# A change to a kernel

A Trainium2 kernel in raw Bass. Each change is traced through the code before it is run; then its result is given, and at the end why.

## The inputs

From the reference program:

~~~python
kernel_name = 'mk_gnn_resnorm_d4_gnn_r64_be6ec7'
~~~

The reference program's inputs, by name, type and shape:

~~~text
x: float32 [50000, 128]
src: int32 [12500]
dst: int32 [12500]
edge_attr_128: float32 [12500, 128]
edge_type_8: int32 [12500]
L0_gnn_W1: float32 [384, 128]
L0_gnn_b1: float32 [128]
L0_gnn_W2: float32 [128, 128]
L0_gnn_b2: float32 [128]
L0_gnn_U1: float32 [256, 128]
L0_gnn_ub1: float32 [128]
L0_gnn_U2: float32 [128, 128]
L0_gnn_ub2: float32 [128]
L0_gnn_gamma: float32 [128]
L0_gnn_beta: float32 [128]
L1_gnn_W: float32 [128, 256]
L1_gnn_b: float32 [128]
L2_gnn_W_rel: float32 [8, 128, 128]
L2_gnn_W_self_w: float32 [128, 128]
L2_gnn_W_self_b: float32 [128]
L3_gnn_W1: float32 [256, 128]
L3_gnn_b1: float32 [128]
L3_gnn_W2: float32 [128, 1]
L3_gnn_b2: float32 [1]
L3_gnn_Wl: float32 [128, 128]
L3_gnn_bl: float32 [128]
~~~

## The kernel

This version passes the check below. Parts that the changes do not touch are left out, as marked.

~~~python
import concourse.bass as bass
from concourse import mybir
from contextlib import ExitStack
F32, BF16, I32, U32 = mybir.dt.float32, mybir.dt.bfloat16, mybir.dt.int32, mybir.dt.uint32
ALU = mybir.AluOpType
ACT = mybir.ActivationFunctionType
N, E, D, R = 50000, 12500, 128, 8
P, T = 125, 4
B = P * T
G = E // B
AW = 132
SINK = B
# ... lines 13 to 15 left out
def nth(amount, g, par):
    return (g - par) * (amount // 2) + amount
# ... lines 18 to 24 left out
class Banks:
    def __init__(self, m, products, read):
        self.m, self.K, self.read = m, products, read
    def bank(self, k):
        return self.m.pm[k % 3]
    def free(self, eng, g, k):
        before = k - 3 if k > 2 else max(range(k, self.K, 3)) - self.K
        if not (isinstance(g, int) and self.K * g + before < 0):
            eng.wait_ge(self.read, self.K * g + before + 1)
# ... lines 34 to 148 left out
class Dedupe:
    def __init__(self, nc, m, sb, sem, lead, width):
        self.nc, self.m, self.lead, self.width = nc, m, lead, width
        self.krow = [sb(f"krow{i}", [P, B], I32) for i in range(2)]
        self.key = sb("key", [P, T])
        self.same = sb("same", [P, T, B], BF16)
# ... lines 155 to 158 left out
        if lead:
# ... lines 160 to 163 left out
            self.off_done, self.lidx_done = sem("off_done"), sem("lidx_done")
    def dve_same(self, dve, g, par, ids):
        nc, m = self.nc, self.m
        if self.lead:
            dve.wait_ge(self.lidx_done, g)
        dve.wait_ge(self.same_done, g)
        nc.vector.tensor_copy(self.key[:, :], ids).then_inc(self.key_done, 1)
        dve.wait_ge(self.key_done, g + 1)
        dve.wait_ge(self.sum_mm, g)
        for j in range(T):
            last = nc.vector.tensor_scalar(self.same[:, j, :], self.krow[par][:, :], self.key[:, j:j + 1], None,
                                           ALU.is_equal)
        last.then_inc(self.same_done, 1)
        if self.lead:
            dve.wait_ge(self.same_done, g + 1)
            dve.wait_ge(self.cnt_mm, g)
            for j in range(T):
                last = nc.vector.tensor_tensor(self.early[:, j, :], self.same[:, j, j * P:(j + 1) * P],
                                               m.before[:, :], ALU.mult)
            last.then_inc(self.early_done, 1)
    def pe_count(self, pe, g):
        nc, m = self.nc, self.m
        pe.wait_ge(self.early_done, g + 1)
        pe.wait_ge(self.lidx_done, g)
        for i in range(T):
            for j in range(i + 1):
                lhs = self.early[:, i, :] if i == j else self.same[:, j, i * P:(i + 1) * P]
                last = nc.tensor.matmul(m.pz[0:P, i:i + 1], lhs, m.onesb[0:P, 0:1], start=(j == 0), stop=(j == i))
        last.then_inc(self.cnt_mm, 1)
    def dve_lead(self, dve, g, par, stored, summed):
        nc, m = self.nc, self.m
        dve.wait_ge(self.lidx_done, g)
# ... lines 196 to 203 left out
        dve.wait_ge(stored, nth(16, g, par) - 16)
        if not (isinstance(g, int) and g < 2):
            dve.wait_ge(summed, 64 * (g - 1))
        nc.vector.tensor_copy(self.lidx[par][:, :], self.off[:, :]).then_inc(self.lidx_done, 1)
# ... lines 208 to 217 left out
    def pe_sum(self, pe, g, msg):
# ... lines 219 to 223 left out
        for i in range(T):
            for j in range(T):
                for n, x in enumerate(parts):
                    last = nc.tensor.matmul(m.pa[i // 2][0:P, (i % 2) * AW:(i % 2) * AW + w],
                                            self.same[:, j, i * P:(i + 1) * P], x[:, j, :],
# ... lines 229 to 244 left out
def edges_mlp(nc, m, a):
    with ExitStack() as ctx:
        sb, sem, pool_sem = allocate(nc, m, ctx, "p0")
        ids = [sb(f"ids{i}", [P, 2 * T], I32) for i in range(2)]
# ... lines 249 to 256 left out
        ids_in = [sem(f"ids_in{i}") for i in range(2)]
# ... lines 258 to 266 left out
        mm_done, mm_read = sem("mm_done"), sem("mm_read")
        exp_done, ln_done, low_done, prepared = sem("exp_done"), sem("ln_done"), sem("low_done"), sem("prepared")
        sp_began, pool_began = sem("sp_began"), sem("pool_began")
        dd = Dedupe(nc, m, sb, sem, lead=True, width=AW)
# ... lines 271 to 273 left out
        banks = Banks(m, K, mm_read)
# ... lines 275 to 280 left out
        def _(sp):
            def until(signal, value):
                sp.wait_ge(signal, value)
                settled(sp, sp_began)
            def load(g, par):
                until(src_in[par], nth(64, g, par) - 64)
                until(dst_in[par], nth(64, g, par) - 64)
                if not (isinstance(g, int) and g < 2):
                    until(dd.same_done, g - 1)
                    until(t_done, J * (g - 1))
                sp.dma_start(ids[par][:, 0:T], src_v[bass.ds(g, 1), :, :].rearrange("g p t -> (g p) t"),
                             allow_slow_non_contiguous=True).then_inc(ids_in[par], 16)
                sp.dma_start(ids[par][:, T:2 * T], dst_v[bass.ds(g, 1), :, :].rearrange("g p t -> (g p) t"),
                             allow_slow_non_contiguous=True).then_inc(ids_in[par], 16)
                sp.dma_start(dd.krow[par][:, :], a["src"][bass.ds(B * g, B)].partition_broadcast(P)
                             ).then_inc(ids_in[par], 16)
                sp.dma_start(ea[par][:, :, :], ea_v[bass.ds(g, 1), :, :, :].rearrange("g p t n -> (g p) t n")).then_inc(ea_in[par], 16)
# ... lines 298 to 304 stand in the diff
                             gx[par][:, :, :].rearrange("p t n -> p (t n)")).then_inc(x_stored[par], 16)
# ... lines 306 to 311 stand in the diff
                until(dd.lidx_done, g + 1)
                sp.dma_start(m.lead[0][bass.ds(g, 1), :, :].rearrange("g p n -> (g p) n"),
                             dd.lidx[par][:, :].bitcast(I32)).then_inc(lead_stored[par], 16)
            load(0, 0)
            load(1, 1)
            for g in range(G):
                sp.dma_start(zero_v[0][g], m.zero[0:P, :]).then_inc(cleared, 16)
            for t in m.table:
                sp.dma_start(t[N:N + SINK, :].rearrange("(p r) n -> p (r n)", p=P),
# ... lines 321 to 333 stand in the diff
                sp.wait_ge(lead_stored[par], 16 * n)
            sp.wait_ge(cleared_next, 16 * G)
        @block.gpsimd
        def _(pool):
            clear_spent(pool, m)
            def gather(g, par):
                pool.wait_ge(ids_in[par], nth(48, g, par))
                pool.wait_ge(x_stored[par], nth(16, g, par) - 16)
                if not (isinstance(g, int) and g < 2):
                    pool.wait_ge(t_done, J * (g - 1))
                settled(pool, pool_began)
                for s, got in ((0, src_in), (1, dst_in)):
                    for j in range(T):
                        k = T * s + j
                        pool.indirect_dma_start(out=gx[par][:, k, :], out_offset=None, in_=a["x"][:, :],
                                                in_offset=index(ids[par][:, k:k + 1].bitcast(U32))
                                                ).then_inc(got[par], 16)
            def scatter(g, par):
                pool.wait_ge(dd.lidx_done, g + 1)
                pool.wait_ge(dd.sum_copied, 2 * (g + 1))
                pool.wait_ge(summed, 64 * g)
                settled(pool, pool_began)
                for j in range(T):
                    pool.indirect_dma_start(out=m.table[0][:, :], out_offset=index(dd.lidx[par][:, j:j + 1]),
                                            in_=out[par][:, j, :], in_offset=None, compute_op=ALU.add
                                            ).then_inc(summed, 16)
# ... lines 360 to 382 stand in the diff
            def turn(g, par, k, tiles):
                pe.wait_ge(t_copied, J * g + k + 1)
                bank = m.pt[(par * J + k) % 2]
                for j in range(T):
                    last = nc.tensor.transpose(bank[:, j * P:(j + 1) * P], tiles(j), m.ident[0:P, 0:P])
                last.then_inc(t_done, 1)
# ... lines 389 to 394 left out
            def node_output(g, par, q):
                k = [k for k in NODE if NODE[k] == q][0]
                pe.wait_ge(mm_read, K * g + k + 1)
# ... lines 398 to 400 left out
            def step(g, par):
                pe.wait_ge(dx_in[par], nth(32, g, par))
                pe.wait_ge(src_in[par], nth(64, g, par))
                turn(g, par, 0, lambda j: gx[par][:, j, :])
                pe.wait_ge(dst_in[par], nth(64, g, par))
                turn(g, par, 1, lambda j: gx[par][:, T + j, :])
                pe.wait_ge(ea_in[par], nth(16, g, par))
                turn(g, par, 2, lambda j: ea[par][:, j, :])
                turn(g, par, 3, lambda j: dx[par][:, j, :])
# ... lines 410 to 415 left out
                turn(g, par, 4, lambda j: dx[par][:, T + j, :])
                node_hidden(g, 1)
                turn(g, par, 5, lambda j: dx[par][:, 2 * T + j, :])
                node_hidden(g, 2)
                turn(g, par, 6, lambda j: dx[par][:, 3 * T + j, :])
                if not (isinstance(g, int) and g == 0):
                    dd.pe_sum(pe, g - 1, msg[:, :, :])
                node_hidden(g, 3)
                pe.wait_ge(mm_read, K * g + 0 + 1)
# ... lines 425 to 433 left out
                dd.pe_count(pe, g)
# ... lines 435 to 437 left out
            dd.pe_sum(pe, G - 1, msg[:, :, :])
        @block.scalar
        def _(act):
# ... lines 441 to 450 left out
            def sums(g, par):
                if not (isinstance(g, int) and g < 2):
                    act.wait_ge(summed, 64 * (g - 1))
                dd.act_sum(act, g, out[par])
            def step(g, par):
# ... lines 456 to 458 left out
                act.wait_ge(h_stored[par], nth(64, g, par) - 64)
# ... lines 460 to 464 left out
                if not (isinstance(g, int) and g == 0):
# ... lines 466 to 471 left out
        def _(dve):
# ... lines 473 to 475 left out
            def finish(g, k, buf, bias):
                dve.wait_ge(ln_done, 5 * g + HID[k] + 1)
                dve_softplus(nc, dve, low_done, 5 * g + HID[k] + 1, banks.bank(k)[:, 0:B], buf, bias
                             ).then_inc(mm_read, 1)
            def step(g, par):
# ... lines 481 to 485 left out
                dve.wait_ge(dd.sum_mm, g)
                nc.vector.tensor_copy(msg[:, :, 0:D], banks.bank(4)[0:P, :].rearrange("p (t n) -> p t n", t=T)
                                      ).then_inc(mm_read, 1)
                dve.wait_ge(ids_in[par], nth(48, g, par))
                dd.dve_same(dve, g, par, ids[par][:, 0:T])
                finish(g, 5, dhid[par][3][:, :], m.b_ub1)
                for q in range(Q):
                    if q == 3:
                        dd.dve_lead(dve, g, par, lead_stored[par], summed)
                    dve.wait_ge(mm_done, K * g + 7 + q)
                    nc.vector.bn_stats(m.stats[:, bass.ds(Q * g + q, 1), :].rearrange("p a b -> p (a b)"),
                                       banks.bank(6 + q)[:, 0:B]).then_inc(mm_read, 1)
            each_step(dve, step)
def nodes_mlp(nc, m, a):
    with ExitStack() as ctx:
        sb, sem, pool_sem = allocate(nc, m, ctx, "p1")
        ids = [sb(f"ids{i}", [P, 2 * T], I32) for i in range(2)]
# ... lines 503 to 510 left out
        ids_in = [sem(f"ids_in{i}") for i in range(2)]
# ... lines 512 to 517 left out
        mm_done, mm_read = sem("mm_done"), sem("mm_read")
# ... lines 519 to 528 left out
        def _(sp):
            def until(signal, value):
                sp.wait_ge(signal, value)
                settled(sp, sp_began)
            def load(g, par):
                if not (isinstance(g, int) and g < 2):
                    until(ga_in[par], nth(128, g, par) - 128)
                    until(t_done, J * (g - 1))
                sp.dma_start(ids[par][:, 0:T], src_v[bass.ds(g, 1), :, :].rearrange("g p t -> (g p) t"),
                             allow_slow_non_contiguous=True).then_inc(ids_in[par], 16)
                sp.dma_start(ids[par][:, T:2 * T], dst_v[bass.ds(g, 1), :, :].rearrange("g p t -> (g p) t"),
                             allow_slow_non_contiguous=True).then_inc(ids_in[par], 16)
                sp.dma_start(xs[par][:, :, :].rearrange("p t n -> p (t n)"),
                             m.state[0][bass.ds(g, 1), :, :].rearrange("g p n -> (g p) n")).then_inc(xs_in[par], 16)
            def store(g, par):
                sp.dma_start(zero_v[bass.ds(g, 1), :, :].rearrange("g p n -> (g p) n"),
                             m.zero[0:P, :]).then_inc(cleared_next, 16)
                until(deg_done, g + 1)
                sp.dma_start(m.degree[bass.ds(g, 1), :, :].rearrange("g p n -> (g p) n"),
                             deg[par][:, :]).then_inc(deg_stored[par], 16)
                for e, k in ((0, 1), (1, 2)):
                    until(mm_read, K * g + k + 1)
                    sp.dma_start(m.slot_hidden[bass.ds(2 * g + e, 1), :, :].rearrange("g p n -> (g p) n"),
                                 h1[par][e][:, :]).then_inc(h_stored[par], 16)
# ... lines 553 to 568 left out
        def _(pool):
            clear_spent(pool, m)
            def step(g, par):
                pool.wait_ge(ids_in[par], nth(32, g, par))
# ... lines 573 to 576 left out
                for k in range(2 * T):
                    pool.indirect_dma_start(out=ga[par][:, k, :], out_offset=None, in_=m.table[0][:, :],
                                            in_offset=index(ids[par][:, k:k + 1].bitcast(U32))).then_inc(ga_in[par], 16)
            def squares(g):
                pool.wait_ge(mm_read, K * g + 5)
# ... lines 582 to 595 left out
        def _(pe):
            def turn(g, k, tiles):
                pe.wait_ge(t_copied, J * g + k + 1)
                for j in range(T):
                    last = nc.tensor.transpose(m.pt[k % 2][:, j * P:(j + 1) * P], tiles(j), m.ident[0:P, 0:P])
                last.then_inc(t_done, 1)
# ... lines 602 to 607 left out
            def output(g, k, hid):
                pe.wait_ge(mm_read, K * g + k - 3 + 1)
# ... lines 610 to 623 left out
            def step(g, par):
                pe.wait_ge(xs_in[par], nth(16, g, par))
                turn(g, 0, lambda j: xs[par][:, j, :])
                pe.wait_ge(ga_in[par], nth(128, g, par))
# ... lines 628 to 643 left out
        def _(act):
# ... lines 645 to 653 left out
            def step(g, par):
# ... lines 655 to 657 left out
                act.wait_ge(h_stored[par], nth(32, g, par) - 32)
# ... lines 659 to 664 left out
        def _(dve):
            def finish(g, k, buf):
                dve.wait_ge(ln_done, 3 * g + k + 1)
                dve_softplus(nc, dve, low_done, 3 * g + k + 1, banks.bank(k)[:, 0:B], buf, m.b_ub1).then_inc(mm_read, 1)
# ... lines 669 to 672 left out
            def step(g, par):
                dve.wait_ge(ga_in[par], nth(128, g, par))
                dve.wait_ge(deg_stored[par], nth(16, g, par) - 16)
# ... lines 676 to 678 left out
                if not (isinstance(g, int) and g == 0):
# ... lines 680 to 686 left out
                nc.vector.tensor_copy(base[:, :, :], u0).then_inc(mm_read, 1)
                dve.wait_ge(mm_done, K * g + 5)
                dve.wait_ge(mm_read, K * g + 4)
                nc.vector.tensor_tensor(diff[:, :, :], u1, base[:, :, :], ALU.subtract).then_inc(diff_done, 1)
                nc.vector.tensor_tensor(both[:, :, :], u1, base[:, :, :], ALU.add).then_inc(mm_read, 1)
# ... lines 692 to 753 left out
def layers(nc, m, a, phase, out):
    plan = dense_plan(phase)
    S = len(plan)
    with ExitStack() as ctx:
        sb, sem, pool_sem = allocate(nc, m, ctx, f"l{phase}")
        ends = [("end", e) for e in range(2)]
        nodes = [("node", s, l) for s in range(S) for l in (3, 2, 1, 0)]
        if S == 2:
            units = [ends[0]] + nodes[0:4] + [ends[1]] + nodes[4:8]
        elif S == 1:
            units = ends + nodes
        else:
            units = ends
        U = len(units)
        def turns_of(u):
            if u[0] == "node":
# ... lines 770 to 776 stand in the diff
        order += [("turn", t) for t in turns_of(units[0])]
        for n, u in enumerate(units):
            if n + 1 < U:
                order += [("turn", t) for t in turns_of(units[n + 1])]
            order += [("y", u)]
# ... lines 782 to 789 stand in the diff
                        order += late.pop(0)
        order += [("norm", units[-1])]
        for piece in late:
            order += piece
        jobs = [t for kind, *t in order if kind == "turn"]
        jobs = [t[0] for t in jobs]
        prods = [p[1] if p[0] == "y" else p for p in order if p[0] in ("y", "rel", "z")]
        J, K = max(len(jobs), 1), len(prods)
        normed = [p[1] for p in order if p[0] == "norm"]
        ids = [sb(f"ids{i}", [P, 2 * T], I32) for i in range(2)]
# ... lines 800 to 804 left out
        if phase in (2, 4):
# ... lines 806 to 823 left out
        st, mv = sb("st", [P, U, T, 6]), sb("mv", [P, U, T, 2])
        logv, rstd, bias = (sb(x, [P, U, T]) for x in ("logv", "rstd", "bias"))
        width = D if phase == 1 else AW
        ids_in = [sem(f"ids_in{i}") for i in range(2)]
# ... lines 828 to 831 left out
        nx_in = [sem(f"nx_in{i}") for i in range(2)] if S else None
        n_stored = [sem(f"n_stored{i}") for i in range(2)] if S else None
# ... lines 834 to 837 left out
        mm_done, mm_read = sem("mm_done"), sem("mm_read")
        st_done, mv_done, log_done, rstd_done, x_done = (sem(x) for x in ("st_done", "mv_done", "log_done",
                                                                          "rstd_done", "x_done"))
        pre_part, pre_done, y_part = (sem(x) for x in ("pre_part", "pre_done", "y_part"))
        msg_done, msg_part = sem("msg_done"), sem("msg_part")
# ... lines 843 to 845 left out
        dd = Dedupe(nc, m, sb, sem, lead=(phase == 2), width=width) if phase < 4 else None
        banks = Banks(m, K, mm_read)
# ... lines 848 to 851 left out
        IDS = {1: 48, 2: 64, 3: 48, 4: 32}[phase]
# ... lines 853 to 857 left out
        def x_of(u, par):
            if u[0] == "end":
# ... lines 860 to 863 left out
        def layer_of(u):
            return phase - 1 if u[0] == "end" else u[2]
        def message(par):
            return xo[par][:, T:2 * T, :] if phase == 1 else msg[:, :, :]
        def count(seq, item, g):
            return len(seq) * g + seq.index(item) + 1
        def read(item, g):
            return K * g + prods.index(item) + 1 if item in prods else J * g + jobs.index(item) + 3
        def bank_of(item):
            return banks.bank(prods.index(item))
        def nodes_wait(eng, g, par, u):
            p = slot_par(u[1], par)
            if S == 2:
                eng.wait_ge(nx_in[p], 32 * (g + 1))
            else:
                eng.wait_ge(nx_in[p], nth(32, g, par))
        block = ctx.enter_context(nc.Block())
        @block.sync
        def _(sp):
            def until(signal, value):
                sp.wait_ge(signal, value)
                settled(sp, sp_began)
            def whole(t, g):
                return t[bass.ds(g, 1), :, :].rearrange("g p n -> (g p) n")
            def flat(t):
# ... lines 889 to 896 stand in the diff
                sp.dma_start(ids[par][:, T:2 * T], dst_v[bass.ds(g, 1), :, :].rearrange("g p t -> (g p) t"),
                             allow_slow_non_contiguous=True).then_inc(ids_in[par], 16)
                if phase < 4:
                    keys = a["dst" if phase == 2 else "src"]
                    sp.dma_start(dd.krow[par][:, :], keys[bass.ds(B * g, B)].partition_broadcast(P)
                                 ).then_inc(ids_in[par], 16)
                if phase == 2:
                    sp.dma_start(kinds[par][:, :], kind_v[bass.ds(g, 1), :, :].rearrange("g p t -> (g p) t"),
                             allow_slow_non_contiguous=True).then_inc(ids_in[par], 16)
                sp.dma_start(flat(xs[par][:, :, :]), whole(m.state[phase - 1], g)).then_inc(xs_in[par], 16)
                if phase in (2, 4):
                    sp.dma_start(deg[par][:, :], whole(m.degree, g)).then_inc(xs_in[par], 16)
                if phase == 1:
                    for e in range(2):
                        sp.dma_start(hs[par][e][:, :], whole(m.slot_hidden, 2 * g + e)).then_inc(xs_in[par], 16)
            def load_rows(g, par):
                if phase == 2:
                    return
                if not (isinstance(g, int) and g < 2):
                    until(summed, (128 if phase == 4 else 64) * (g - 1))
                for e in range(2 if phase == 4 else 1):
                    sp.dma_start(rows[par][:, T * e:T * (e + 1)], whole(m.lead[e], g)).then_inc(rows_in[par], 16)
# ... lines 919 to 922 left out
            def store_nodes(g, s, par):
                if phase == 1:
                    at = (g - 2, 1) if s == 0 else (g - 1, 0)
                elif isinstance(g, int) and g < 3:
                    at = {2: ((G - 2, 1), (G - 1, 0), (G - 1, 1)), 3: tuple((G - 3 + i, 2) for i in range(3))}[phase][g]
                else:
                    at = (g - 3, phase)
                until(x_done, count(normed, ("node", s, 3), g))
                if phase > 1 or not (isinstance(g, int) and (g < 1 or (g < 2 and s == 0))):
                    p = slot_par(s, par)
                    sp.dma_start(whole(oq[at[1]], at[0]), flat(m.xb[4][1 - p][:, :, :])).then_inc(n_stored[p], 16)
# ... lines 934 to 954 stand in the diff
            load(0, 0)
            load(1, 1)
            load_rows(0, 0)
            load_rows(1, 1)
            for g in range(ahead if S else 0):
                for s in range(S):
                    load_nodes(g, s, g % 2)
            def one(g, par):
                nodes_next = ahead if S and g + ahead < G else None
# ... lines 964 to 966 left out
            with sp.Fori(4, G - 3, 2) as g:
                step(g, 0, ahead if S else None, True)
                step(g + 1, 1, ahead if S else None, True)
# ... lines 970 to 976 left out
            for p in range(2 if S else 0):
                sp.wait_ge(n_stored[p], 16 * sum(slot_par(s, g % 2) == p for g in range(G) for s in range(S)))
            if phase == 1:
                sp.wait_ge(cleared_next, 16 * G)
        @block.gpsimd
        def _(pool):
            clear_spent(pool, m)
# ... lines 984 to 990 stand in the diff
                                            in_offset=index(ids[par][:, k:k + 1].bitcast(U32))).then_inc(ga_in[par], 16)
            def scatter(g, par):
                pool.wait_ge(dd.sum_copied, 2 * (g + 1))
                if phase == 2:
                    pool.wait_ge(dd.lidx_done, g + 1)
                else:
                    pool.wait_ge(rows_in[par], nth(ROWS, g, par))
                pool.wait_ge(summed, 64 * g)
                settled(pool, pool_began)
                for j in range(T):
                    at = dd.lidx[par][:, j:j + 1] if phase == 2 else rows[par][:, j:j + 1].bitcast(U32)
# ... lines 1002 to 1008 stand in the diff
                for k in range(T * e, T * e + T):
                    pool.indirect_dma_start(out=out[:, :], out_offset=index(rows[par][:, k:k + 1].bitcast(U32)),
                                            in_=xo[par][:, k, :], in_offset=None, bounds_check=N - 1,
# ... lines 1012 to 1046 stand in the diff
                pool.wait_ge(summed, 128 * G)
            else:
                split(G - 1, 0)
                scatter(G - 1, 0)
                pool.wait_ge(summed, 64 * G)
        @block.tensor
        def _(pe):
            def turn(g, par, job):
                kind, u = job
                if kind == "msg":
                    pe.wait_ge(x_done, count(normed, ("end", u), g))
                    tiles = xo[par][:, T * u:T * (u + 1), :]
                elif kind == "sum":
                    pe.wait_ge(pre_done, g + 1)
                    tiles = ga[par][:, T * u[1]:T * (u[1] + 1), 0:D]
                elif kind == "emb":
                    pe.wait_ge(pre_done, g + 1)
                    tiles = emb[:, T * u[1]:T * (u[1] + 1), :]
                else:
                    if u[0] == "end":
                        pe.wait_ge(xs_in[par], nth(XS, g, par))
                    elif u[1] == 0:
                        pe.wait_ge(x_done, U * g)
                    else:
                        pe.wait_ge(x_done, count(normed, ("node", 0, u[2] - 1), g))
                    tiles = x_of(u, par)[0]
                pe.wait_ge(t_copied, J * g + jobs.index(job) + 1)
                bank = m.pt[(par * J + jobs.index(job)) % 2]
                for j in range(T):
                    last = nc.tensor.transpose(bank[:, j * P:(j + 1) * P], tiles[:, j, :], m.ident[0:P, 0:P])
                last.then_inc(t_done, 1)
# ... lines 1078 to 1080 left out
            def y(g, par, u):
                l = layer_of(u)
                if l == 0:
                    if u[0] == "end":
                        pe.wait_ge(xs_in[par], nth(XS, g, par))
# ... lines 1086 to 1090 left out
                else:
                    w = {1: m.l1w[:, 0, :], 2: m.l2w[:, :], 3: m.wl[:, :]}[l]
                    pairs = [(xT[t], m.l1w[:, 1, :] if t[0] == "sum" else w) for t in turns_of(u)]
                    pe.wait_ge(t_copied, read(turns_of(u)[-1], g))
# ... lines 1095 to 1100 left out
                                                start=False, stop=(i == len(pairs) - 1 and j == T - 1))
                last.then_inc(mm_done, 1)
            def step(g, par):
                for kind, *arg in order:
                    if kind == "turn":
# ... lines 1106 to 1112 stand in the diff
                    elif kind == "rel":
                        j, h = arg
                        pe.wait_ge(t_copied, read(("msg", 0), g))
                        bank = product(g, ("rel", j, h))
                        nc.tensor.matmul(bank[0:P, :], xT[("msg", 0)][:, j * P:(j + 1) * P],
                                         m.wrel[:, 4 * h:4 * h + 4, :].rearrange("p r n -> p (r n)"),
                                         start=True, stop=True).then_inc(mm_done, 1)
                    elif kind == "z":
                        pe.wait_ge(t_copied, read(("msg", 1), g))
# ... lines 1122 to 1126 left out
                    elif kind == "logit":
                        pe.wait_ge(mm_read, read(("z",), g))
# ... lines 1129 to 1134 left out
            if phase < 4:
                dd.pe_sum(pe, G - 1, message(0))
        @block.scalar
        def _(act):
            nc.scalar.preload_act_table_set(TABLES)
            act.sem_inc(t_copied, 2)
            def step(g, par):
                for kind, *arg in order:
                    if kind == "turn":
# ... lines 1144 to 1147 left out
                    elif kind == "stat":
                        n = units.index(arg[0])
                        act.wait_ge(mv_done, U * g + n + 1)
                        nc.scalar.activation(logv[:, n, :], mv[:, n, :, 1], ACT.Ln, bias=m.eps[0:P, :]).then_inc(log_done, 1)
                        act.wait_ge(log_done, U * g + n + 1)
                        nc.scalar.activation(rstd[:, n, :], logv[:, n, :], ACT.Exp, scale=-0.5).then_inc(rstd_done, 1)
                    elif kind == "norm":
                        u, n = arg[0], units.index(arg[0])
                        o = x_of(u, par)[1]
                        act.wait_ge(bias_done, U * g + n + 1)
# ... lines 1158 to 1160 left out
                        last.then_inc(x_done, 1)
                    elif kind == "logit":
                        act.wait_ge(gate_arg, g + 1)
                        nc.scalar.activation(gate[:, :], gate[:, :], ACT.Exp, scale=-1.0).then_inc(gate_exp, 1)
                    elif kind == "sum" and not (isinstance(g, int) and g == 0):
                        copy_sums(g - 1, 1 - par)
            def copy_sums(g, par):
                if not (isinstance(g, int) and g < 2):
                    act.wait_ge(summed, 64 * (g - 1))
                dd.act_sum(act, g, sums[par])
# ... lines 1171 to 1177 left out
        def _(dve):
            if phase in (2, 3):
                nc.vector.memset(msg[:, :, D:AW], 0.0).then_inc(msg_part, 1)
                dve.wait_ge(msg_part, 1)
            if phase == 2:
                nc.vector.memset(msg[:, :, D:D + 1], 1.0).then_inc(msg_part, 1)
                dve.wait_ge(msg_part, 2)
            def tile(t, u, j):
                return t[:, T * u[1] + j, :]
            def prepare(g, par):
# ... lines 1188 to 1196 left out
                dve.wait_ge(ga_in[par], nth(128, g, par))
                if phase in (2, 4):
                    dve.wait_ge(xs_in[par], nth(XS, g, par))
# ... lines 1200 to 1207 left out
                elif phase == 3:
# ... lines 1209 to 1211 left out
                elif phase == 4:
# ... lines 1213 to 1227 left out
            def y(g, par, u):
# ... lines 1229 to 1231 left out
                dve.wait_ge(mm_done, count(prods, u, g))
                if u[0] == "end":
                    dve.wait_ge(xs_in[par], nth(XS, g, par))
                    dve.wait_ge(x_stored[par], nth(16, g, par) - 16) if phase < 4 else None
                    if phase == 4 and not (isinstance(g, int) and g < 2):
                        dve.wait_ge(summed, 128 * (g - 1))
                    if phase == 1 and not (isinstance(g, int) and g < 2):
                        dve.wait_ge(dd.sum_mm, g - 1)
                else:
                    if u[2] == 0:
                        nodes_wait(dve, g, par, u)
                    if u[2] == 3:
                        if S == 2:
                            dve.wait_ge(n_stored[slot_par(u[1], par)], 16 * g)
                        else:
                            dve.wait_ge(n_stored[slot_par(u[1], par)], nth(16, g, par) - 16)
                    else:
                        if u[1] == 0:
                            dve.wait_ge(t_done, J * g)
                        else:
                            dve.wait_ge(t_done, count(jobs, ("x", ("node", 0, u[2] + 1)), g))
                if l < 2:
                    nc.vector.tensor_tensor(o, bank, x, ALU.add).then_inc(mm_read, 1)
                else:
                    if l == 2 and u[0] == "end":
                        for j in range(T):
                            last = nc.vector.scalar_tensor_tensor(bank[:, j, :], tile(ga[par], u, j)[:, 0:D],
                                                                  factor[:, 0, T * u[1] + j:T * u[1] + j + 1],
                                                                  bank[:, j, :], ALU.mult, ALU.add)
                        last.then_inc(y_part, 1)
                        dve.wait_ge(y_part, 2 * g + u[1] + 1)
# ... lines 1263 to 1278 stand in the diff
                    elif kind == "stat":
                        u, n = arg[0], units.index(arg[0])
                        o = x_of(u, par)[1]
                        dve.wait_ge(mm_read, read(u, g))
# ... lines 1283 to 1285 left out
                        dve.wait_ge(st_done, U * g + n + 1)
# ... lines 1287 to 1290 left out
                    elif kind == "norm":
                        n = units.index(arg[0])
                        dve.wait_ge(rstd_done, U * g + n + 1)
                        nc.vector.scalar_tensor_tensor(bias[:, n, :], mv[:, n, :, 0], -1.0, rstd[:, n, :], ALU.mult,
                                                       ALU.mult).then_inc(bias_done, 1)
                    elif kind == "rel":
                        j, h = arg
                        item = ("rel", j, h)
                        bank = bank_of(item)[0:P, :].rearrange("p (r n) -> p r n", r=4)
                        dve.wait_ge(mm_done, count(prods, item, g))
                        if h == 0:
# ... lines 1302 to 1308 stand in the diff
                        if h == 1:
                            dve.wait_ge(mm_read, read(item, g))
                            if j == 0:
                                dve.wait_ge(dd.sum_mm, g)
                            ins = nc.vector.tensor_reduce(msg[:, j, 0:D], prod[j % 2][:, :, :].rearrange("p r n -> p n r"),
                                                          mybir.AxisListType.X, ALU.add)
                            ins.then_inc(msg_done if j == T - 1 else msg_part, 1)
                    elif kind == "z":
                        bank = bank_of(("z",))[:, 0:B]
                        dve.wait_ge(mm_done, count(prods, ("z",), g))
                        dve.wait_ge(logit_mm, g)
                        nc.vector.tensor_scalar(hid[:, :], bank, m.b_v1, 0.0, ALU.add, ALU.max).then_inc(mm_read, 1)
                    elif kind == "logit":
# ... lines 1322 to 1324 left out
                    elif kind == "weigh":
                        dve.wait_ge(gate_exp, g + 1)
                        dve.wait_ge(dd.sum_mm, g)
                        nc.vector.tensor_scalar(gate[:, :], gate[:, :], 1.0, None, ALU.add).then_inc(msg_part, 1)
                        dve.wait_ge(msg_part, 2 * g + 2)
                        nc.vector.reciprocal(gate[:, :], gate[:, :]).then_inc(msg_part, 1)
                        dve.wait_ge(msg_part, 2 * g + 3)
                        nc.vector.tensor_copy(msg[:, :, D], gate[:, :])
                        dve.wait_ge(x_done, count(normed, ("end", 1), g))
# ... lines 1334 to 1343 left out
def drain(nc, m, out):
    with ExitStack() as ctx:
# ... lines 1346 to 1351 left out
        st_done, mv_done, log_done, rstd_done, x_done = (sem(x) for x in ("st_done", "mv_done", "log_done",
                                                                          "rstd_done", "x_done"))
# ... lines 1354 to 1359 left out
        def _(sp):
            for n, (t, l) in enumerate(units):
                if l == 3:
                    sp.wait_ge(x_done, n + 1)
# ... lines 1364 to 1367 left out
        def _(pe):
            for n, (t, l) in enumerate(units):
                bank = m.pt[n % 2]
                if n:
                    pe.wait_ge(x_done, n)
# ... lines 1373 to 1394 left out
        def _(dve):
            for n, (t, l) in enumerate(units):
# ... lines 1397 to 1418 left out
                last.then_inc(x_done, 1)
                dve.wait_ge(x_done, n + 1)
# ... lines 1421 to 1430 left out
        m.before = sb("before", [P, P], BF16)
# ... lines 1432 to 1457 left out
        m.lead = [dram(f"lead{i}", (G, P, T), I32) for i in range(2)]
# ... lines 1459 to 1463 left out
        for phase in (1, 2, 3):
# ... lines 1465 to 1487 left out
~~~

## The check

Each version is built for the chip and then run in the instruction-level simulator with its race detector on. The run must end, and the outputs must be finite and agree with the reference within bounds. A version can fail by a data race, a semaphore race, a deadlock, NaN or inf, wrong values, a read of memory that it has not written, or a refusal by the build. The simulator fills memory that was never written with NaN and refuses most reads of bytes that still belong to an earlier tile.

## Change 1, to the kernel above

~~~diff
--- before.py
+++ after.py
@@ -298,7 +298,7 @@
                 for lo, hi in ((0, 112), (112, P)):
                     sp.dma_start(dx[par][lo:hi, :, :].rearrange("p r n -> p (r n)"),
                                  x_v[bass.ds(g, 1), lo:hi, :].rearrange("g p n -> (g p) n")).then_inc(dx_in[par], 16)
-            def store(g, par):
+            def store(g, par, more=True):
                 until(src_in[par], nth(64, g, par))
                 until(dst_in[par], nth(64, g, par))
                 sp.dma_start(m.state[0][bass.ds(g, 1), :, :].rearrange("g p n -> (g p) n"),
@@ -306,6 +306,8 @@
                 sp.dma_start(zero_v[1][bass.ds(g, 1), :, :].rearrange("g p n -> (g p) n"),
                              m.zero[0:P, :]).then_inc(cleared_next, 16)
                 for k, q in NODE.items():
+                    if q == 3 and more:
+                        load(g + 2, par)
                     until(mm_read, K * g + k + 1)
                     sp.dma_start(m.hidden[bass.ds(Q * g + q, 1), :, :].rearrange("g p n -> (g p) n"),
                                  dhid[par][q][:, :]).then_inc(h_stored[par], 16)
@@ -321,13 +323,10 @@
                              m.zero[0:P, 0:T * AW]).then_inc(cleared, 16)
             with sp.Fori(0, G - 3, 2) as g:
                 store(g, 0)
-                load(g + 2, 0)
                 store(g + 1, 1)
-                load(g + 3, 1)
             store(G - 3, 0)
-            load(G - 1, 0)
-            store(G - 2, 1)
-            store(G - 1, 0)
+            store(G - 2, 1, False)
+            store(G - 1, 0, False)
             for par, n in ((0, (G + 1) // 2), (1, G // 2)):
                 sp.wait_ge(x_stored[par], 16 * n)
                 sp.wait_ge(h_stored[par], 64 * n)
@@ -360,23 +359,20 @@
             def split(g):
                 pool.wait_ge(mm_read, K * g + 4 + 1)
                 dd.pool_split(pool, g, msg[:, :, :])
+            def turn(g, par, more=True):
+                split(g)
+                if more:
+                    gather(g + 2, par)
+                scatter(g, par)
             gather(0, 0)
             gather(1, 1)
             pool.wait_ge(cleared, 16 * (G + 4))
-            split(0)
-            scatter(0, 0)
-            gather(2, 0)
-            split(1)
-            scatter(1, 1)
-            with pool.Fori(3, G, 2) as g:
-                gather(g, 1)
-                split(g - 1)
-                scatter(g - 1, 0)
-                gather(g + 1, 0)
-                split(g)
-                scatter(g, 1)
-            split(G - 1)
-            scatter(G - 1, 0)
+            turn(0, 0)
+            with pool.Fori(1, G - 2, 2) as g:
+                turn(g, 1)
+                turn(g + 1, 0)
+            turn(G - 2, 1, False)
+            turn(G - 1, 0, False)
             pool.wait_ge(summed, 64 * G)
         @block.tensor
         def _(pe):
@@ -770,7 +766,7 @@
                 return [("x", u)] if u[2] else []
             return {1: [], 2: [("x", u), ("sum", u)], 3: [("x", u)], 4: [("emb", u)]}[phase]
         order, jobs = [], []
-        summing = 3 if S == 2 else 1
+        summing = 3 if S == 2 else 2
         late = {1: [], 2: [[("turn", ("msg", 0))]] + [[("rel", j, h)] for j in range(T) for h in range(2)],
                 3: [[("turn", ("msg", 0)), ("turn", ("msg", 1))], [("z",)], [("logit",)], [("weigh",)]],
                 4: []}[phase]
@@ -782,8 +778,8 @@
             if n:
                 order += [("norm", units[n - 1])]
             order += [("stat", u)]
-            if n == summing and phase < 4:
-                order += [("sum",), ("same",)]
+            if phase < 4:
+                order += {0: [("sum",)], 1: [("same",), ("count",)], 2: [("lead",)]}.get(n - summing, [])
             if n >= 2:
                 for _ in range(2 if phase == 2 else 1):
                     if late:
@@ -889,8 +885,10 @@
                 return t.rearrange("p t n -> p (t n)")
             def load(g, par):
                 if not (isinstance(g, int) and g < 2):
-                    until(x_done, U * (g - 1))
-                    if phase < 4:
+                    until(mm_read, read(("end", 1), g - 2))
+                    if phase == 2:
+                        until(dd.lidx_done, g - 1)
+                    elif phase < 4:
                         until(dd.same_done, g - 1)
                 sp.dma_start(ids[par][:, 0:T], src_v[bass.ds(g, 1), :, :].rearrange("g p t -> (g p) t"),
                              allow_slow_non_contiguous=True).then_inc(ids_in[par], 16)
@@ -934,21 +932,28 @@
                 else:
                     sp.sem_inc(n_stored[slot_par(s, par)], 16)
             def step(g, par, nodes_next, load_next):
-                for s in range(S):
-                    store_nodes(g, s, par)
+                def next_nodes(s):
                     if nodes_next is not None:
                         until(x_done, count(normed, ("node", s, 0), g))
                         load_nodes(g + nodes_next, s, par if nodes_next == 2 else 1 - par)
                 if phase == 1:
                     sp.dma_start(whole(zero_v, g), m.zero[0:P, :]).then_inc(cleared_next, 16)
-                until(x_done, U * (g + 1))
+                if S:
+                    store_nodes(g, 0, par)
+                if S == 2:
+                    next_nodes(0)
+                if load_next:
+                    load(g + 2, par)
+                until(x_done, count(normed, ("end", 1), g))
                 if phase < 4:
                     sp.dma_start(whole(m.state[phase], g), flat(xo[par][:, :, :])).then_inc(x_stored[par], 16)
                 if phase == 2:
                     until(dd.lidx_done, g + 1)
                     sp.dma_start(whole(m.lead[1], g), dd.lidx[par][:, :].bitcast(I32)).then_inc(lead_stored[par], 16)
-                if load_next:
-                    load(g + 2, par)
+                if S == 2:
+                    store_nodes(g, 1, par)
+                if S:
+                    next_nodes(S - 1)
                 if not (isinstance(g, int) and (g == 0 or g == G - 1)):
                     load_rows(g + 1, 1 - par)
             ahead = 2 if S == 1 else 1
@@ -984,7 +989,7 @@
             def gather(g, par, e):
                 pool.wait_ge(ids_in[par], nth(IDS, g, par))
                 if not (isinstance(g, int) and g < 2):
-                    pool.wait_ge(x_done, U * (g - 1))
+                    pool.wait_ge(mm_read, read(("end", 1), g - 2))
                 settled(pool, pool_began)
                 for k in range(T * e, T * e + T):
                     pool.indirect_dma_start(out=ga[par][:, k, :], out_offset=None, in_=m.table[phase - 1][:, :],
@@ -1002,7 +1007,7 @@
                     pool.indirect_dma_start(out=m.table[phase][:, :], out_offset=index(at), in_=sums[par][:, j, :],
                                             in_offset=None, compute_op=ALU.add).then_inc(summed, 16)
             def finals(g, par, e):
-                pool.wait_ge(x_done, U * (g + 1))
+                pool.wait_ge(x_done, count(normed, ("end", e), g))
                 pool.wait_ge(rows_in[par], nth(ROWS, g, par))
                 pool.wait_ge(summed, 128 * g + 64 * e)
                 settled(pool, pool_began)
@@ -1012,35 +1017,34 @@
                                             oob_is_err=False).then_inc(summed, 16)
             def split(g, par):
                 if phase == 1:
-                    pool.wait_ge(x_done, U * (g + 1))
+                    pool.wait_ge(x_done, count(normed, ("end", 1), g))
                     dd.pool_split(pool, g, xo[par][:, T:2 * T, :])
                 else:
                     pool.wait_ge(msg_done, g + 1)
                     dd.pool_split(pool, g, msg[:, :, :])
-            def turn(g, par):
-                more = not isinstance(g, int) or g + 1 < G
+            def turn(g, par, more=True):
                 if phase == 4:
                     for e in range(2):
                         finals(g - 1, 1 - par, e)
                         if more:
-                            gather(g + 1, 1 - par, e)
+                            gather(g + 2, par, e)
                     return
-                if phase > 1 and more:
-                    gather(g + 1, 1 - par, 0)
-                    gather(g + 1, 1 - par, 1)
                 split(g - 1, 1 - par)
                 scatter(g - 1, 1 - par)
+                if phase > 1 and more:
+                    gather(g + 2, par, 0)
+                    gather(g + 2, par, 1)
             if phase > 1:
-                for g in range(2):
-                    gather(g, g, 0)
-                    gather(g, g, 1)
+                for g in range(3):
+                    gather(g, g % 2, 0)
+                    gather(g, g % 2, 1)
             turn(1, 1)
             turn(2, 0)
             with pool.Fori(3, G - 2, 2) as g:
                 turn(g, 1)
                 turn(g + 1, 0)
-            turn(G - 2, 1)
-            turn(G - 1, 0)
+            turn(G - 2, 1, False)
+            turn(G - 1, 0, False)
             if phase == 4:
                 finals(G - 1, 0, 0)
                 finals(G - 1, 0, 1)
@@ -1106,7 +1110,7 @@
                         turn(g, par, arg[0])
                     elif kind == "y":
                         y(g, par, arg[0])
-                    elif kind == "same" and phase == 2:
+                    elif kind == "count" and phase == 2:
                         dd.pe_count(pe, g)
                     elif kind == "sum" and not (isinstance(g, int) and g == 0):
                         dd.pe_sum(pe, g - 1, message(1 - par))
@@ -1263,16 +1267,20 @@
                     nc.vector.scalar_tensor_tensor(o, bank, 0.0, x, ALU.max, ALU.add).then_inc(mm_read, 1)
             def step(g, par):
                 for kind, *arg in order:
-                    if kind == "same":
-                        dve.wait_ge(ids_in[par], nth(IDS, g, par))
-                        dd.dve_same(dve, g, par, ids[par][:, T:2 * T] if phase == 2 else ids[par][:, 0:T])
+                    if kind == "sum":
                         if phase == 2:
+                            dve.wait_ge(ids_in[par], nth(IDS, g, par))
                             nc.vector.tensor_copy(kindf[:, :], kinds[par][:, :]).then_inc(msg_part, 1)
                             dve.wait_ge(msg_part, 5 * g + 3)
                             nc.vector.tensor_tensor(kmask[:, :, :], kindf[:, :].unsqueeze(2).to_broadcast([P, T, R]),
                                                     m.relation[:, :].unsqueeze(1).to_broadcast([P, T, R]),
                                                     ALU.is_equal).then_inc(msg_part, 1)
                             dve.wait_ge(msg_part, 5 * g + 4)
+                    elif kind == "same":
+                        dve.wait_ge(ids_in[par], nth(IDS, g, par))
+                        dd.dve_same(dve, g, par, ids[par][:, T:2 * T] if phase == 2 else ids[par][:, 0:T])
+                    elif kind == "lead":
+                        if phase == 2:
                             dd.dve_lead(dve, g, par, lead_stored[par], summed)
                     elif kind == "y":
                         y(g, par, arg[0])
@@ -1302,7 +1310,7 @@
                             if j == 1:
                                 dve.wait_ge(msg_done, g)
                             else:
-                                dve.wait_ge(msg_part, 5 * g + (5 if j == 2 else 6 if j == 3 else 2))
+                                dve.wait_ge(msg_part, 5 * g + (5 if j == 2 else 6 if j == 3 else 4))
                         nc.vector.tensor_tensor(prod[j % 2][:, 4 * h:4 * h + 4, :], bank,
                                                 kmask[:, j, 4 * h:4 * h + 4].unsqueeze(2).to_broadcast([P, 4, D]),
                                                 ALU.mult).then_inc(mm_read, 1)
~~~

### Trace

1. The diff, in order.
 - Edges SP: `load(g + 2, par)` moves into `store`, ahead of the `q == 3` hidden store. It touches `ids`, `krow`, `ea`, `dx`, and the tail calls change.
 - Edges Pool: the order becomes split(g), gather(g+2), scatter(g).
 - Order list: `summing` goes from 1 to 2 for S below 2. The items "sum", "same"+"count" and "lead" fall on three successive units.
 - Layers SP: `load` waits on `mm_read` of end 1 plus `lidx_done` or `same_done`. The step is reordered: store 0, nodes 0, load, xo store, store 1, nodes.
 - Layers Pool: gathers go two ahead and wait on `mm_read`. `finals` and `split` wait on x_done of one end. There are three prologue gathers.
 - PE: `pe_count` is keyed on "count".
 - DVE: kmask goes to "sum", `dve_same` to "same", `dve_lead` to "lead". The rel wait changes from 5g+2 to 5g+4.

2. Edges trip counts, with G = 25. `Fori(0, 22, 2)` runs store 0..21, which loads 2..23, and store(22) loads 24. Stores 23 and 24 pass False. On Pool, turn(0) gathers 2, the loop over g = 1..21 runs turns 1..22 and gathers 3..24, and turns 23 and 24 gather nothing. Every block is loaded, gathered, split and scattered once.

3. Does the earlier load overwrite something still read? load(g+2) waits `src_in` at nth(64,g+2,par)-64 = nth(64,g,par), `same_done` at g+1 and `t_done` at J*(g+1). `ids` are read by the step-g gathers (closed by `src_in`/`dst_in`) and by the key copy (closed by `same_done`). `krow` is read in `dve_same`, which `same_done` also closes. `ea` and `dx` are read by turns 2..6, closed by `t_done`. The load used to follow `until(dd.lidx_done, g + 1)` as well, so `dve_lead` matters. Its printed lines read `off`, and its arguments carry no ids. Lines 196 to 203 are left out, so a read of `krow` there cannot be excluded. `dve_same` waits for `lidx_done` before it rewrites `key`, which fits a lead that works from `key`.

4. Can edges deadlock? Pool turn(0): split(0) needs `mm_read` K*0+5. gather(2) needs load(2), which SP reaches after the hidden stores ahead of q = 3, same_done 1 and t_done J. PE step 0 finishes its turns with no scatter. scatter(0) then needs sum_copied 2, from `pe_sum(0)` in step 1, which uses gather(1). Middle trip: `dve_lead(g)` waits summed 64(g-1), that is scatter(g-2). It sits behind gather(g), which needs step g-2 only. No wait points forward. gx is still guarded by x_stored and t_done in `gather`.

5. Layers order. `store_nodes` and the slot indices give S = 2 for phase 1, one slot for phases 2 and 3, and none for phase 4. Phase 1: sum n=3, same n=4, end 1 n=5. Phases 2 and 3, with units end0, end1, l3, l2, l1, l0: sum n=2, same/count n=3, lead n=4. All fall below U. Phase 2 late pieces: n=2 msg turn and rel(0,0); n=3 rel(0,1) and rel(1,0); n=4 rel(1,1) and rel(2,0); n=5 rel(2,1) and rel(3,0); tail rel(3,1).

6. Is kmask ready before rel(0,0)? "sum" is appended before the late pieces of n=2, so DVE writes it first and waits `msg_part` 5g+4. Counts: 2 initial, kindf 5g+3, kmask 5g+4, reduces j=0,1,2 give 5g+5, 5g+6 and 5g+7 = 5(g+1)+2. The new constant 4 is already met at that point and covers the j=2 reduce of the former step. j=2 waits 5, j=3 waits 6, j=1 waits `msg_done` g: all still match `prod`. The rewrite of kmask follows rel(3,1) of the former step, whose `mm_read` DVE waited for.

7. Does msg survive until `pe_sum(g-1)` has read it? rel(0,1) waits `dd.sum_mm` g before its reduce, and PE issues the sum at n=2 before rel. Phase 3 "weigh" at n=5 waits sum_mm g too. `dve_same(g)` waits sum_mm g before rewriting `same`. `pe_count` at n=3 waits early_done g+1, which DVE gives at n=3 without needing PE beyond n=2. Lead comes one unit later. No cycle.

8. Phase 1 split no longer waits for the whole step. Could it overwrite split parts that `pe_sum(g-1)` still reads? `pool_split(g)` now starts after x_done of end 1, n=5. That y product follows the sum at n=3 on PE, and the Trainium skill's TensorE page states that MATMULs complete in program order. So the sum of g-1 has been read. xo is rewritten in step g+2 only after sum_mm g+1 and the x_stored wait.

9. Layers load. `mm_read` of end 1 at g means that both ends' y are done on DVE, and PE's matmuls and transposes of `xs` and `hs` before them. Order: end0 precedes end1 for every S. `krow` and `ids` close by same_done; `kinds` is read in "sum", before lead, and lidx_done g+1 covers it. `deg` is read in `prepare`, which precedes the ends of its own step through pre_done (its full body is left out).

10. Gathers into `ga[par]`. gather(g+2) waits the same value. Readers are `prepare`, the PE "sum" turns, and the phase 3 y read `tile(ga[par], u, j)`, which y_part covers before the end's mm_read. All printed `mm_read` increments in `layers` are on DVE, which the skill calls a strict FIFO queue, so the count names that product. Each gather adds 64, so two reach the 128 DVE waits for.

11. Pool trips in layers: prologue 0,1,2; turn(1) gathers 3, turn(2) 4, loop turns 3..22 gather 5..24, turns 23 and 24 none. gather(2) needs load(2) in SP step 0, which needs end 1 of step 0 and lidx_done 1. Lead(0) has no integer summed wait. Phase 4: turn(g) runs finals(g-1,0), gather(g+2,0), finals(g-1,1), gather(g+2,1). Step g's y waits summed 128(g-1), that is finals up to g-2, finished in turn(g-1). No cycle. `finals` e reads only the xo half whose norm it waited for.

12. SP order in layers. Step g: load(g+2) needs lead(g), which waits scatter(g-2) (turn g-1) and the lead store of SP step g-2. load_rows(g+1) waits summed 64g, or 128g in phase 4. That is turn(g), whose preceding gather(g+1) belongs to SP step g-1, and in phase 4 gather(g+2,0) belongs to the load already issued. For S=2, load_nodes(g+1,0) comes before the xo store and store_nodes(g,1) after. DVE's node(1,3) waits n_stored 16*g, from steps before g. The state store waits x_done of end 1, which includes end 0. All closed.

13. Weighing. No printed line yields a failure. The riskiest new access is gather(g+2) into `ga[par]` while step g is still running, closed by `pool.wait_ge(mm_read, read(("end", 1), g - 2))`. What remains is the unprinted `dve_lead` and `prepare`. If either read a loaded buffer late, a data race would come first. The forecast is a pass.

Verdict before the run: it passes the check (chance of passing: 77 in 100).

### Result

The version passed the check.

## Why change 1 passed

A near version read memory that it had not written, or went out of bounds:

~~~text
RuntimeError: Attempt to read data for sbuf tensor l2_kmask (id: 162) accessed memory that's potentially conflicting with
  - l1_xT0 (line 43, 
~~~

From that version to this one:

~~~diff
--- before.py
+++ after.py
@@ -1268,8 +1268,7 @@
             def step(g, par):
                 for kind, *arg in order:
-                    if kind == "same":
-                        dve.wait_ge(ids_in[par], nth(IDS, g, par))
-                        dd.dve_same(dve, g, par, ids[par][:, T:2 * T] if phase == 2 else ids[par][:, 0:T])
+                    if kind == "sum":
                         if phase == 2:
+                            dve.wait_ge(ids_in[par], nth(IDS, g, par))
                             nc.vector.tensor_copy(kindf[:, :], kinds[par][:, :]).then_inc(msg_part, 1)
                             dve.wait_ge(msg_part, 5 * g + 3)
@@ -1278,4 +1277,7 @@
                                                     ALU.is_equal).then_inc(msg_part, 1)
                             dve.wait_ge(msg_part, 5 * g + 4)
+                    elif kind == "same":
+                        dve.wait_ge(ids_in[par], nth(IDS, g, par))
+                        dd.dve_same(dve, g, par, ids[par][:, T:2 * T] if phase == 2 else ids[par][:, 0:T])
                     elif kind == "lead":
                         if phase == 2:
@@ -1309,5 +1311,5 @@
                                 dve.wait_ge(msg_done, g)
                             else:
-                                dve.wait_ge(msg_part, 5 * g + (5 if j == 2 else 6 if j == 3 else 2))
+                                dve.wait_ge(msg_part, 5 * g + (5 if j == 2 else 6 if j == 3 else 4))
                         nc.vector.tensor_tensor(prod[j % 2][:, 4 * h:4 * h + 4, :], bank,
                                                 kmask[:, j, 4 * h:4 * h + 4].unsqueeze(2).to_broadcast([P, 4, D]),
~~~

In phase 2 the order list puts "sum" at n = 2 and "same" at n = 3. The late pieces begin at n = 2 with the msg turn and `("rel", 0, 0)`. On DVE, that first rel reads `kmask`, so the mask must be built before "same".

The passing version builds it under `if kind == "sum":`, which is appended in the same trip ahead of the late pieces. It then waits `dve.wait_ge(msg_part, 5 * g + 4)`. The rel wait now ends in `else 4`: two memsets, `kindf` and `kmask` make 4 in step 0.

The near version built the mask under "same", one unit after rel(0,0), and kept the wait at 5g+2. The two memsets already meet 2 in step 0, so DVE reads `l2_kmask` before any write. The message says this memory potentially conflicts with `l1_xT0`, a tensor of the previous phase. That fits unwritten bytes reused from an earlier allocation. Moving the build decides the case. The constant 4 alone could not cure it, because both instructions sit in one DVE program, and a wait ahead of its own producer would not be met (not run).

The rule that most reads of another tensor's leftover bytes are refused comes from the check, and that this read is refused comes from the message. The order comes from the code.

The trace in hindsight. Step 6 decided it: "sum" precedes the late pieces, and the count of 4 holds when recounted. Step 7 has one false detail: "without needing PE beyond n=2". At n = 3 DVE runs `y` for that unit before "same", and it waits `mm_done` for the n = 3 product. PE issues that product ahead of `pe_count`, so there is still no cycle. Step 9 is too broad in saying that `krow` and `ids` "close by same_done": the layers `load` waits on `same_done` only in phases 1 and 3, on `lidx_done` in phase 2, and in phase 4 only on the `mm_read` of end 1. Step 13 named the `ga` gathers as riskiest, while the near run shows that `kmask` was the place that broke. Step 3 rested on the unprinted part of `dve_lead`, step 8 on the body of `pool_split`, and step 9 on `prepare`. The pass reports no race from them in the simulator. It settles nothing about the chip.

To carry over. When items of a shared per-engine order list are split or moved, check in the first trip that each buffer's write still precedes its first reader, and recount the semaphore constant that the reader waits for.
